# A change to a kernel

A Trainium2 kernel in raw Bass. Each change is traced through the code before it is run; then its result is given, and at the end why.

## The inputs

The reference program's inputs, by name, type and shape:

~~~text
x: float32 [6250, 256]
src: int32 [200000]
dst: int32 [200000]
L0_gnn_W1: float32 [256, 256]
L0_gnn_att_src1: float32 [4, 64]
L0_gnn_att_dst1: float32 [4, 64]
L0_gnn_b1: float32 [256]
L0_gnn_W2: float32 [256, 256]
L0_gnn_att_src2: float32 [1, 256]
L0_gnn_att_dst2: float32 [1, 256]
L0_gnn_b2: float32 [256]
L0_ffn_gate_w: float32 [256, 8]
L0_ffn_gate_b: float32 [8]
L0_ffn_W1: float32 [8, 256, 512]
L0_ffn_b1: float32 [8, 512]
L0_ffn_W2: float32 [8, 512, 256]
L0_ffn_b2: float32 [8, 256]
~~~

## The kernel

This version passes the check below. Parts that the changes do not touch are left out, as marked.

~~~python
import concourse.bass as bass
from concourse import mybir
from contextlib import ExitStack
F32 = mybir.dt.float32
I32 = mybir.dt.int32
BF16 = mybir.dt.bfloat16
U32 = mybir.dt.uint32
ALU = mybir.AluOpType
ACT = mybir.ActivationFunctionType
AX = mybir.AxisListType
RMAX = bass.bass_isa.ReduceOp.max
P = 128
N = 6250
E = 200000
D = 256
HEADS = 4
HID = 512
EXPERTS = 8
NT = -(-N // P)
LAST = N - (NT - 1) * P
# ... lines 21 to 27 left out
ITEMS = STEPS * ST
# ... lines 29 to 33 left out
SLOT_TILES = (2 * N + EXPERTS * (P - 1)) // P
SLOT_TILES += SLOT_TILES % 2
SLOTS = SLOT_TILES * P
class Done:
    def __init__(self, eng, sem, base=0):
        self.eng, self.sem, self.base, self.n = eng, sem, base, 0
    def then_wait(self, instruction, carrier=None, before=0):
        self.n += 1
        instruction.then_inc(self.sem, 1)
        self.eng.wait_ge(self.sem, self.base + self.n)
# ... lines 44 to 47 left out
        self.eng, self.ops, self.cell, self.sem = eng, vector_or_gpsimd, cell, sem
# ... lines 49 to 52 left out
def steps(eng, count, body, ways=2, peeled=1):
    for step in range(ways * peeled):
        body(step, step % ways, step // ways)
    tail = count - ways - count % ways
    with eng.Fori(peeled, tail // ways) as turn:
        for way in range(ways):
            body(turn * ways + way, way, turn)
    for step in range(tail, count):
        body(step, step % ways, step // ways)
def number(step):
    return isinstance(step, int)
def early(step):
    return number(step) and step < 2
def build(nc, x, src, dst, w1, a_src1, a_dst1, b1, w2, a_src2, a_dst2, b2,
          gate_w, gate_b, fw1, fb1, fw2, fb2, out):
    with ExitStack() as ctx:
        keep = Buffers(nc, ctx)
        k = keep.sb
        keep.ident = k("ident", [P, P], F32)
        keep.ones = k("ones", [P, P], F32)
        keep.cell = k("cell", [P, 4], F32)
        keep.col = k("col", [P, P], F32)
        keep.minus_node = k("minus_node", [P, 1], F32)
        keep.bank = [ctx.enter_context(nc.psum_tensor(f"bank{n}", [P, 512], F32)) for n in range(8)]
        keep.acc = k("acc", [P, NT + 1, D + HEADS], F32)
        dram = lambda name, shape, dt: nc.dram_tensor(name, shape, dt, kind="Internal").ap()
        keep.src_win = dram("src_windows", [WROWS, W], I32)
        keep.dst_win = dram("dst_windows", [WROWS, W], I32)
        keep.loc_row = dram("loc_row", [BLOCKS * P, W], BF16)
# ... lines 82 to 89 stand in the diff
            eb.src_idx = eb.sb("src_idx", [P, ITEMS, G], I32)
            eb.dst_loc = eb.sb("dst_loc", [P, ITEMS, G], F32)
            eb.tile_of = eb.sb("tile_of", [1, BLOCKS * P], I32)
            eb.sd = eb.sb("sd", [P, NT, 2 * HEADS], F32)
            eb.du = eb.sb("du", [P, NT + 1, 2 * HEADS], F32)
# ... lines 95 to 97 left out
            plan_phase(nc, keep, eb, src, dst)
            weights_phase(nc, keep, eb, 1, w1, a_src1, a_dst1, HEADS)
            project_phase(nc, keep, eb, 1, HEADS, x, None)
            shift_phase(nc, keep, eb, 1, HEADS)
            edge_phase(nc, keep, eb, 1, HEADS)
            weights_phase(nc, keep, eb, 2, w2, a_src2, a_dst2, 1)
            project_phase(nc, keep, eb, 2, 1, None, b1)
            shift_phase(nc, keep, eb, 2, 1)
            edge_phase(nc, keep, eb, 2, 1, clear=keep.sent)
        keep.clear_semaphores()
        with ExitStack() as ffn_ctx:
            fb = keep.within(ffn_ctx)
# ... lines 110 to 114 left out
            fb.pick = fb.sb("pick", [P, NT, 2], F32)
            fb.slot = fb.sb("slot", [P, 2, NT], I32)
# ... lines 117 to 122 left out
class Buffers:
# ... lines 124 to 128 left out
    def sb(self, name, shape, dt):
        return self.ctx.enter_context(self.nc.sbuf_tensor(name, shape, dt))
    def sem(self, name):
        self.sems.append(self.nc.alloc_semaphore(name=name))
        return self.sems[-1]
# ... lines 134 to 137 left out
def plan_phase(nc, kp, eb, src, dst):
    main = E // W
    rest = E - main * W
    with ExitStack() as ctx:
# ... lines 142 to 165 left out
        const_done = b.sem("const_done")
# ... lines 167 to 177 left out
        stored = b.sem("stored")
# ... lines 179 to 182 left out
        with nc.Block() as block:
            @block.gpsimd
            def _(pool):
                done = Done(pool, pool_done)
                done.then_wait(nc.gpsimd.memset(kp.ident[:, :], 0.0))
                nc.gpsimd.affine_select(out=kp.ident[:, :], in_=kp.ident[:, :], compare_op=ALU.not_equal, fill=1.0,
                                        base=0, pattern=[[-1, P]], channel_multiplier=1).then_inc(const_done, 1)
                nc.gpsimd.iota(kp.col[:, :], [[1, P]], base=0, channel_multiplier=0,
                               allow_small_or_imprecise_dtypes=True).then_inc(const_done, 1)
                nc.gpsimd.iota(kp.minus_node[:, :], [[0, 1]], base=0, channel_multiplier=-1,
                               allow_small_or_imprecise_dtypes=True).then_inc(const_done, 1)
                nc.gpsimd.iota(low[:, :], [[P, NT + 1]], base=0, channel_multiplier=0,
                               allow_small_or_imprecise_dtypes=True).then_inc(const_done, 1)
                nc.gpsimd.iota(item[:, :], [[P, BLOCKS]], base=0, channel_multiplier=1,
                               allow_small_or_imprecise_dtypes=True).then_inc(const_done, 1)
                pool.wait_ge(win_ready, 1)
                for blk in range(BLOCKS):
                    if blk >= 2:
                        pool.wait_ge(val_ready, 2 * (blk - 1))
                    for n, table in enumerate((kp.src_win, kp.dst_win)):
                        pool.indirect_dma_start(raw[:, blk % 2, n, :], None, table,
                                                bass.IndirectOffsetOnAxis(win_i[:, blk:blk + 1], 0)).then_inc(
# ... lines 205 to 237 left out
            def _(dve):
# ... lines 239 to 247 left out
                dve.wait_ge(const_done, 5)
# ... lines 249 to 264 left out
                done.then_wait(nc.vector.tensor_single_scalar(low_of[:, :], tile_f[:, :], float(P), ALU.mult))
# ... lines 266 to 272 left out
                done.then_wait(nc.vector.tensor_single_scalar(win_f[:, :], win_f[:, :], float(WROWS - 1), ALU.min))
# ... lines 274 to 286 left out
            def _(pe):
                pe.wait_ge(count_ready, 1)
                nc.tensor.matmul(kp.bank[0][:, 0:NT + 1], kp.ones[0:rows, :], count[:, :], start=True, stop=True
                                 ).then_inc(c_ready, 1)
                for blk in range(BLOCKS):
                    pe.wait_ge(val_ready, 2 * (blk + 1))
                    if blk >= 2:
                        pe.wait_ge(stored, 2 * G * (blk - 1))
                    for n in range(2):
                        for g in range(G):
                            last = nc.tensor.transpose(kp.bank[1 + 2 * (blk % 2) + n][:, g * P:(g + 1) * P],
                                                       val[:, blk % 2, n, g * P:(g + 1) * P], kp.ident[:, :])
                    last.then_inc(turned, 1)
            @block.scalar
            def _(act):
                for blk in range(BLOCKS):
                    act.wait_ge(turned, blk + 1)
                    few = min(P, ITEMS - blk * P)
                    for n, dest in enumerate((eb.src_idx, eb.dst_loc)):
                        for g in range(G):
                            nc.scalar.copy(dest[:, blk * P:blk * P + few, g],
                                           kp.bank[1 + 2 * (blk % 2) + n][:, g * P:g * P + few]).then_inc(stored, 1)
                act.wait_ge(stored, 2 * G * BLOCKS)
# ... lines 310 to 324 left out
            def _(sp):
                for c in range(2):
                    sp.dma_start(eb.wx[:, c, 0:D], w[c * P:(c + 1) * P, :]).then_inc(w_in, 16)
                sp.wait_ge(zeroed, 1)
                with nc.allow_non_contiguous_dma(reason="one column of attention weights per head"):
                    for n, vec in enumerate((a_src, a_dst)):
                        for h in range(heads):
                            for r0 in range(h * per, (h + 1) * per, min(per, P)):
                                c, p0, m = r0 // P, r0 % P, min(per, P)
                                sp.dma_start(a[p0:p0 + m, c, n * heads + h:n * heads + h + 1],
                                             vec[h:h + 1, r0 - h * per:r0 - h * per + m].rearrange("o m -> m o")
                                             ).then_inc(a_in, 16)
            @block.vector
            def _(dve):
                nc.vector.memset(a[:, :, :], 0.0).then_inc(zeroed, 1)
                dve.wait_ge(turned, 1)
                for c in range(2):
                    last = nc.vector.tensor_copy(wt[:, c, :], kp.bank[c][:, 0:D])
                last.then_inc(wt_ready, 1)
                dve.wait_ge(product, 1)
                for c in range(2):
                    last = nc.vector.tensor_copy(eb.wx[:, c, D:D + 2 * heads], kp.bank[2 + c][:, 0:2 * heads])
                last.then_inc(copied, 1)
                dve.wait_ge(copied, 1)
# ... lines 349 to 363 left out
def project_phase(nc, kp, eb, layer, heads, x, bias):
# ... lines 365 to 367 left out
    SETS = 4
    with ExitStack() as ctx:
# ... lines 370 to 380 left out
        x_in = [b.sem(f"x_in{j}_{layer}") for j in range(SETS)]
# ... lines 382 to 387 left out
        y_ready = b.sem(f"y_ready_{layer}")
# ... lines 389 to 398 left out
        with nc.Block() as block:
            @block.sync
            def _(sp):
                if bias is not None:
                    sp.dma_start(bias_b[:, :], bias.unsqueeze(0).to_broadcast([P, D])).then_inc(bias_in, 16)
                def load(t, way, turn):
                    if not number(t) or t >= SETS:
                        sp.wait_ge(y_ready, t - SETS + 1)
                    if number(t) and t == NT - 1:
                        sp.dma_start(xt[0:LAST, way, :], x[t * P:N, :]).then_inc(x_in[way], 16)
                    else:
                        sp.dma_start(xt[:, way, :], x[bass.ds(t * P, P), :]).then_inc(x_in[way], 16)
                if layer == 1:
                    sp.wait_ge(xt_zeroed, 1)
                    steps(sp, NT, load, SETS)
            @block.gpsimd
            def _(pool):
                def store(t, way, turn):
                    pool.wait_ge(kept, t + 1)
                    pool.dma_start(table[bass.ds(t * P, P), :], kp.acc[:, t, 0:R]).then_inc(table_out, 16)
                steps(pool, NT, store, SETS)
                pool.wait_ge(table_out, 16 * NT)
            @block.vector
            def _(dve):
# ... lines 423 to 425 left out
                def begin_norm(t, way, turn):
                    first.base, first.n = t * 2, 0
                    dve.wait_ge(x_in[way], (turn + 1) * 16)
# ... lines 429 to 432 left out
                def end_norm(t, way):
# ... lines 434 to 438 left out
                    nc.vector.tensor_scalar(y[:, way, :], xt[:, way, :], mv[:, way, 0:1], rs[:, way, 1:2],
                                            ALU.subtract, ALU.mult).then_inc(y_ready, 1)
# ... lines 441 to 448 left out
                def end_elu(t, way):
# ... lines 450 to 452 left out
                    nc.vector.scalar_tensor_tensor(y[:, way, :], neg[:, way, :], -1.0, pos[:, way, :], ALU.add,
                                                   ALU.add).then_inc(y_ready, 1)
                def keep(t, way):
# ... lines 456 to 461 left out
                def step(t, way, turn):
                    if not number(t) or t >= 1:
                        keep(t - 1, (way + 3) % SETS)
                    if not number(t) or t + 2 < NT:
                        begin(t + 2, (way + 2) % SETS, turn + (way + 2) // SETS)
                    if not number(t) or t + 1 < NT:
                        end(t + 1, (way + 1) % SETS)
# ... lines 469 to 485 left out
            def _(pe):
                def turn_tile(t, way):
                    pe.wait_ge(y_ready, t + 1)
# ... lines 489 to 502 left out
                def step(t, way, turn):
                    if not number(t) or t + 1 < NT:
                        turn_tile(t + 1, (way + 1) % SETS)
                    multiply(t, way)
# ... lines 507 to 509 left out
            def _(act):
                def halve(t, way):
# ... lines 512 to 515 left out
                    if not number(t) or t >= SETS:
                        act.wait_ge(y_ready, t - SETS + 1)
                    nc.scalar.activation(neg[:, way, :], xt[:, way, :], ACT.Relu, scale=-1.0).then_inc(act_done, 1)
                    nc.scalar.activation(pos[:, way, :], xt[:, way, :], ACT.Relu).then_inc(act_done, 1)
                    act.wait_ge(act_done, t * 2 + 2)
                    nc.scalar.activation(neg[:, way, :], neg[:, way, :], ACT.Exp, scale=-1.0).then_inc(halfway, 1)
# ... lines 522 to 526 left out
                def step(t, way, turn):
                    if not number(t) or t + 2 < NT:
                        halve(t + 2, (way + 2) % SETS)
                    if not number(t) or t + 1 < NT:
                        copy_turned(t + 1, (way + 1) % SETS)
# ... lines 532 to 535 left out
def shift_phase(nc, kp, eb, layer, heads):
    H = heads
    R = D + H
    with ExitStack() as ctx:
# ... lines 540 to 566 left out
        with nc.Block() as block:
            @block.gpsimd
            def _(pool):
# ... lines 570 to 575 left out
                with pool.If(is_wide > 0):
                    met.after_waits(0)
                    with pool.Fori(0, ITEMS) as i:
                        pool.wait_ge(idx_ready, i + 1)
                        met.after_waits(i + 1)
                        for g in range(G):
                            pool.indirect_dma_start(row[:, g, :], None, kp.table[layer - 1],
                                                    bass.IndirectOffsetOnAxis(idx[:, g:g + 1], 0)).then_inc(row_in, 16)
            @block.scalar
            def _(act):
                act.wait_ge(wide_ready, 1)
                is_wide = act.value_load(wide[0:1, 0:1], min_val=0, max_val=1)
                with act.If(is_wide > 0):
                    with act.Fori(0, ITEMS) as i:
                        act.wait_ge(taken, i + 1)
                        nc.scalar.copy(idx[:, :], eb.src_idx[:, i, :]).then_inc(idx_ready, 1)
                act.wait_ge(arg_ready, 1)
                nc.scalar.activation(ws[:, :, 0:H], z[:, :, 0:H], ACT.Exp).then_inc(ws_ready, 1)
            @block.tensor
            def _(pe):
                pe.wait_ge(wide_ready, 1)
                is_wide = pe.value_load(wide[0:1, 0:1], min_val=0, max_val=1)
                with pe.If(is_wide > 0):
                    with pe.Fori(0, ITEMS) as i:
                        pe.wait_ge(cand_ready, i + 1)
                        for g in range(G):
                            for h in range(H):
                                last = nc.tensor.transpose(kp.bank[g][:, h * P:(h + 1) * P], cand[:, g, h, :],
                                                           kp.ident[:, :])
                        last.then_inc(turned, 1)
            @block.vector
            def _(dve):
# ... lines 608 to 612 left out
                done.then_wait(nc.vector.tensor_tensor(ends[0:LAST, H:2 * H], ends[0:LAST, H:2 * H],
# ... lines 614 to 678 left out
def edge_phase(nc, kp, eb, layer, heads, clear=None):
# ... lines 680 to 682 left out
    SETS = 4
# ... lines 684 to 686 left out
    with ExitStack() as ctx:
        b = kp.within(ctx)
        idx = b.sb(f"idx_{layer}", [P, SETS, ST], I32)
# ... lines 690 to 707 left out
        summed = b.sem(f"rows_summed_{layer}")
        added = b.sem(f"sums_added_{layer}")
        weight = kp.bank[0][:, 0:ST * H].rearrange("p (n h) -> p n h", n=ST)
        col = kp.bank[1][:, 0:P]
        du_edge = kp.bank[1][:, P:P + ST * 2 * H].rearrange("p (n c) -> p n c", n=ST)
# ... lines 713 to 719 stand in the diff
            @block.sync
            def _(sp):
# ... lines 722 to 728 stand in the diff
                    step_rows = kp.loc_row[bass.ds(s * ST, ST), :]
                    sp.dma_start(loc[:, way, :], step_rows.rearrange("i w -> (i w)").unsqueeze(0).to_broadcast(
                        [P, ST * P])).then_inc(loc_in[way], 16)
                steps(sp, STEPS, load)
                if clear is not None:
                    sp.wait_ge(sent_zeroed, 16)
            @block.gpsimd
            def _(pool):
                freed = pool.alloc_register(f"pool_rows_freed_{layer}")
                pool.reg_mov(freed, ST)
                def gather(s, way, turn):
                    if not number(s):
                        rows_freed = pool.snap(freed, min_val=ST, max_val=ITEMS)
                    pool.wait_ge(idx_ready, s + 1)
                    if not number(s):
                        pool.wait_ge(summed, rows_freed)
                        pool.reg_add(freed, freed, ST)
                    elif s >= SETS:
                        pool.wait_ge(summed, (s - SETS + 1) * ST)
                    for n in range(ST):
                        pool.indirect_dma_start(rows[:, way, n, 0:R], None, table,
                                                bass.IndirectOffsetOnAxis(idx[:, way, n:n + 1], 0)).then_inc(
                                                    rows_in[way], 16)
                steps(pool, STEPS, gather, SETS)
            @block.scalar
            def _(act):
                def stage(s, way, turn):
                    if not number(s) or s >= SETS:
                        act.wait_ge(rows_in[way], turn * (16 * ST))
                    nc.scalar.copy(idx[:, way, :], eb.src_idx[:, bass.ds(s * ST, ST), 0]).then_inc(idx_ready, 1)
                def make_hit_t(s, way, pair):
                    act.wait_ge(loc_in[way % 2], (pair + 1) * 16)
# ... lines 761 to 767 left out
                    nc.scalar.activation(hit_t[:, way % 2, :, :].rearrange("p n e -> p (n e)"), gap[:, :], ACT.Relu,
                                         bias=kp.ones[:, 0:1], scale=-1.0).then_inc(hit_t_ready, 1)
                def weigh(s, way):
                    a = arg[:, way % 2, :, :]
                    act.wait_ge(arg_ready, s + 1)
                    nc.scalar.activation(a, a, ACT.Relu, scale=-1.0).then_inc(bounded, 1)
                    act.wait_ge(bounded, s + 1)
                    nc.scalar.activation(weight, a, ACT.Exp, scale=-1.0).then_inc(weight_ready, 1)
                    nc.scalar.activation(rows[:, way, :, D:D + H], a, ACT.Exp, scale=-1.0).then_inc(weight_ready, 1)
                def step(s, way, turn):
                    if not number(s) or s + 3 < STEPS:
                        stage(s + 3, (way + 3) % SETS, turn + (way + 3) // SETS)
                    if not number(s) or s + 2 < STEPS:
                        make_hit_t(s + 2, (way + 2) % SETS, turn * 2 + (way + 2) // 2)
                    if not number(s) or s + 1 < STEPS:
                        weigh(s + 1, (way + 1) % SETS)
# ... lines 784 to 790 left out
            def _(pe):
# ... lines 792 to 803 left out
                def sum_rows(s, way, chunks):
                    for n in chunks:
                        if n % PIECE == 0:
                            pe.wait_ge(scaled, s * PIECES + n // PIECE + 1)
                        if not number(s) or s * ST + n >= 4:
                            pe.wait_ge(added, s * ST + n - 3)
                        nc.tensor.matmul(sum_bank[n % 4][:, 0:R], hit[:, way, n, :], rows[:, way, n, 0:R],
                                         start=True, stop=True).then_inc(summed, 1)
                def step(s, way, turn):
                    sum_rows(s, way, range(0, 4))
                    if not number(s) or s + 2 < STEPS:
                        spread_du(s + 2, (way + 2) % SETS)
                    sum_rows(s, way, range(4, ST))
# ... lines 817 to 820 left out
            def _(dve):
# ... lines 822 to 834 left out
                def make_arg(s, way, turn, stage):
                    a = arg[:, way % 2, :, :]
                    if stage == 0:
                        dve.wait_ge(du_kept, s + 1)
                        dve.wait_ge(rows_in[way], (turn + 1) * (16 * ST))
                        nc.vector.tensor_tensor(a, rows[:, way, :, D:D + H], du_edge[:, :, 0:H], ALU.add
                                                ).then_inc(arg_done, 1)
                    if stage == 1:
                        dve.wait_ge(arg_done, s * 2 + 1)
                        nc.vector.scalar_tensor_tensor(a, a, SLOPE, a, ALU.mult, ALU.max).then_inc(arg_done, 1)
# ... lines 845 to 855 left out
                def add_sum(s, n):
                    t = dve.snap(t_regs[n], min_val=0, max_val=NT)
                    if not number(s) or s * ST + n > 0:
                        dve.wait_ge(added, s * ST + n)
                    dve.wait_ge(summed, s * ST + n + 1)
                    nc.vector.tensor_tensor(kp.acc[:, t, 0:R], kp.acc[:, t, 0:R], sum_bank[n % 4][:, 0:R], ALU.add
                                            ).then_inc(added, 1)
                def step(s, way, turn):
# ... lines 864 to 897 left out
                nc.vector.memset(zeros[:, :], 0.0).then_inc(zeros_ready, 1)
# ... lines 899 to 911 left out
                dve.wait_ge(added, ITEMS)
def route_norm_phase(nc, kp, fb, x, b2, gate_w, fw1, fw2, fb1, fb2):
    SETS = 4
    with ExitStack() as ctx:
        b = kp.within(ctx)
        xt = b.sb("mid_xt", [P, SETS, D], F32)
        mid = b.sb("mid_tile", [P, SETS, D], F32)
# ... lines 919 to 928 left out
        x_in = [b.sem(f"mid_x_in{j}") for j in range(SETS)]
# ... lines 930 to 936 left out
        y_ready = b.sem("mid_y_ready")
# ... lines 938 to 943 left out
        with nc.Block() as block:
            @block.sync
            def _(sp):
                sp.dma_start(bias_b[:, :], b2.unsqueeze(0).to_broadcast([P, D])).then_inc(small_in, 16)
                with nc.allow_non_contiguous_dma(reason="gate weights, 8 columns"):
                    sp.dma_start(gate[:, :, :], gate_w.rearrange("(c p) e -> p c e", p=P)).then_inc(small_in, 16)
                sp.wait_ge(zeroed, 1)
                def load(t, way, turn):
                    if not number(t) or t >= SETS:
                        sp.wait_ge(mid_ready, t - SETS + 1)
                    if number(t) and t == NT - 1:
                        sp.dma_start(xt[0:LAST, way, :], x[t * P:N, :]).then_inc(x_in[way], 16)
                    else:
                        sp.dma_start(xt[:, way, :], x[bass.ds(t * P, P), :]).then_inc(x_in[way], 16)
                steps(sp, NT, load, SETS)
            @block.gpsimd
            def _(pool):
                def store(t, way, turn):
                    pool.wait_ge(mid_ready, t + 1)
                    pool.dma_start(kp.mid[bass.ds(t * P, P), :], mid[:, way, :]).then_inc(mid_out[way], 16)
                steps(pool, NT, store, SETS)
                for way in range(SETS):
                    pool.wait_ge(mid_out[way], 16 * ((NT + SETS - 1 - way) // SETS))
            @block.vector
            def _(dve):
# ... lines 969 to 971 left out
                def begin(t, way, turn):
                    first.base, first.n = t * 3, 0
                    dve.wait_ge(x_in[way], (turn + 1) * 16)
                    if not number(t) or t >= SETS:
                        dve.wait_ge(y_kept, t - SETS + 1)
                        dve.wait_ge(turned, t - SETS + 1)
                        dve.wait_ge(mid_out[way], turn * 16)
                    first.then_wait(nc.vector.scalar_tensor_tensor(y[:, way, :], kp.acc[:, t, 0:D], share[:, t:t + 1]
                                                                   if number(t) else share[:, bass.ds(t, 1)],
                                                                   bias_b[:, :], ALU.mult, ALU.add))
                    nc.vector.tensor_tensor(mid[:, way, :], xt[:, way, :], y[:, way, :], ALU.add).then_inc(mid_ready, 1)
                    dve.wait_ge(mid_ready, t + 1)
                    first.then_wait(nc.vector.bn_stats(st[:, way, :], mid[:, way, :]), carrier=met, before=t)
# ... lines 985 to 987 left out
                def end(t, way):
# ... lines 989 to 991 left out
                    nc.vector.tensor_scalar(y[:, way, :], mid[:, way, :], mv[:, way, 0:1], rs[:, way, 1:2],
                                            ALU.subtract, ALU.mult).then_inc(y_ready, 1)
                def keep(t, way):
                    dve.wait_ge(product, t + 1)
                    nc.vector.tensor_single_scalar(fb.logits[:, t, :], kp.bank[2 + way % 2][:, 0:EXPERTS], 1.0,
                                                   ALU.mult).then_inc(kept, 1)
                def step(t, way, turn):
                    if not number(t) or t >= 1:
                        keep(t - 1, (way + 3) % SETS)
                    if not number(t) or t + 2 < NT:
                        begin(t + 2, (way + 2) % SETS, turn + (way + 2) // SETS)
                    if not number(t) or t + 1 < NT:
                        end(t + 1, (way + 1) % SETS)
# ... lines 1005 to 1018 left out
            def _(pe):
                def turn_tile(t, way):
                    pe.wait_ge(y_ready, t + 1)
# ... lines 1022 to 1036 left out
                def step(t, way, turn):
                    if not number(t) or t + 1 < NT:
                        turn_tile(t + 1, (way + 1) % SETS)
                    multiply(t, way)
# ... lines 1041 to 1044 left out
            def _(act):
# ... lines 1046 to 1048 left out
                act.dma_start(fb.b1[:, :, :], fb1.unsqueeze(0).to_broadcast([P, EXPERTS, HID])).then_inc(fb.loads, 16)
                act.dma_start(fb.b2[:, :, :], fb2.unsqueeze(0).to_broadcast([P, EXPERTS, D])).then_inc(fb.loads, 16)
# ... lines 1051 to 1053 left out
                def copy_turned(t, way):
                    act.wait_ge(y_ready, t + 1)
                    nc.scalar.copy(kp.acc[:, t, 0:D], y[:, way, :]).then_inc(y_kept, 1)
# ... lines 1057 to 1060 left out
                def step(t, way, turn):
                    if not number(t) or t + 2 < NT:
                        root(t + 2, (way + 2) % SETS)
                    if not number(t) or t + 1 < NT:
                        copy_turned(t + 1, (way + 1) % SETS)
# ... lines 1066 to 1070 left out
def route_phase(nc, kp, fb, gate_b):
    X = EXPERTS
    with ExitStack() as ctx:
# ... lines 1074 to 1086 left out
        n_i = b.sb("n_i", [P, X], I32)
        n_s = b.sb("n_s", [P, X], I32)
        last_tile = b.sb("last_tile", [P, X], F32)
        base = b.sb("base", [P, X], F32)
# ... lines 1091 to 1093 left out
        gb_in = b.sem("gate_bias_in")
        const_done = b.sem("route_const_done")
        dve_done = b.sem("route_dve_done")
        arg_ready = b.sem("gate_arg_ready")
        exp_ready = b.sem("gate_exp_ready")
        sel_ready = b.sem("selection_ready")
# ... lines 1100 to 1105 stand in the diff
                sp.dma_start(gb[:, :], gate_b.unsqueeze(0).to_broadcast([P, X])).then_inc(gb_in, 16)
            @block.gpsimd
            def _(pool):
                nc.gpsimd.iota(down[:, :], [[-1, X]], base=X, channel_multiplier=0,
                               allow_small_or_imprecise_dtypes=True).then_inc(const_done, 1)
                nc.gpsimd.iota(node[:, :], [[0, 1]], base=0, channel_multiplier=1,
# ... lines 1112 to 1123 stand in the diff
                act.wait_ge(arg_ready, 1)
                nc.scalar.activation(prob[:, :, :], tmp[:, :, :], ACT.Exp).then_inc(exp_ready, 1)
# ... lines 1126 to 1132 stand in the diff
                                 ).then_inc(ranked, 1)
            @block.vector
            def _(dve):
                done = Done(dve, dve_done)
                tt, ts = nc.vector.tensor_tensor, nc.vector.tensor_scalar
                over_e = lambda a: a.unsqueeze(2).to_broadcast([P, NT, X])
# ... lines 1139 to 1145 stand in the diff
                dve.wait_ge(exp_ready, 1)
                done.then_wait(nc.vector.tensor_reduce(top[:, :], prob[:, :, :], AX.X, ALU.add))
                done.then_wait(nc.vector.reciprocal(top[:, :], top[:, :]))
                done.then_wait(tt(prob[:, :, :], prob[:, :, :], over_e(top[:, :]), ALU.mult))
                for a in range(2):
                    done.then_wait(nc.vector.tensor_reduce(fb.pick[:, :, a], prob[:, :, :], AX.X, ALU.max))
                    done.then_wait(tt(tmp[:, :, :], prob[:, :, :], over_e(fb.pick[:, :, a]), ALU.is_equal))
                    done.then_wait(tt(tmp[:, :, :], tmp[:, :, :], over_t(down[:, :]), ALU.mult))
                    done.then_wait(nc.vector.tensor_reduce(top[:, :], tmp[:, :, :], AX.X, ALU.max))
                    done.then_wait(tt(one[:, a, :, :], over_t(down[:, :]), over_e(top[:, :]), ALU.is_equal))
                    if a == 0:
                        done.then_wait(nc.vector.scalar_tensor_tensor(prob[:, :, :], one[:, 0, :, :], -4.0,
                                                                      prob[:, :, :], ALU.mult, ALU.add))
                done.then_wait(tt(tmp[:, :, :], one[:, 0, :, :], one[:, 1, :, :], ALU.add))
                done.then_wait(ts(node[:, :], node[:, :], float(LAST), None, ALU.is_lt))
                ts(tmp[:, NT - 1, :], tmp[:, NT - 1, :], node[:, 0:1], None, ALU.mult).then_inc(sel_ready, 1)
# ... lines 1162 to 1167 left out
                done.then_wait(ts(n_f[:, :], cum[:, NT - 1, :], float(P - 1), None, ALU.add))
# ... lines 1169 to 1173 left out
                done.then_wait(tt(base[:, :], last_tile[:, :], n_f[:, :], ALU.subtract))
                done.then_wait(ts(base[:, :], base[:, :], float(P), None, ALU.mult))
                done.then_wait(tt(cum[:, :, :], cum[:, :, :], tot[:, :, :], ALU.subtract))
                done.then_wait(tt(cum[:, :, :], cum[:, :, :], over_t(base[:, :]), ALU.add))
                done.then_wait(tt(cum[:, :, :].rearrange("p t e -> p (t e)"),
                                  cum[:, :, :].rearrange("p t e -> p (t e)"), kp.bank[0][:, 0:NT * X], ALU.add))
                for a in range(2):
                    done.then_wait(tt(tmp[:, :, :], cum[:, :, :], one[:, a, :, :], ALU.mult))
                    done.then_wait(nc.vector.tensor_reduce(slot_f[:, a, :], tmp[:, :, :], AX.X, ALU.add))
                nc.vector.tensor_copy(fb.slot[:, :, :], slot_f[:, :, :]).then_inc(slots_ready, 1)
                done.then_wait(tt(past[:, :, :], last_tile[0:1, :].unsqueeze(1).to_broadcast([1, P, X]),
                                  kp.col[0:1, :].unsqueeze(2).to_broadcast([1, P, X]), ALU.is_le))
# ... lines 1186 to 1196 stand in the diff
        ye = b.sb("ye", [P, 2, D], F32)
        x_in = [b.sem(f"xe_in{j}") for j in range(2)]
        x_turned = b.sem("xe_turned")
        xet_ready = b.sem("xet_ready")
        up_done = b.sem("up_done")
        hid_ready = b.sem("hid_biased")
        gelu_ready = b.sem("gelu_ready")
        h_turned = b.sem("hid_turned")
# ... lines 1205 to 1210 stand in the diff
            @block.sync
            def _(sp):
# ... lines 1213 to 1226 stand in the diff
            def _(pe):
                def expert(k):
                    return pe.value_load(fb.expert_of[0:1, bass.ds(k, 1)], min_val=0, max_val=EXPERTS - 1)
                def turn_x(k, j, pair):
                    pe.wait_ge(x_in[j], (pair + 1) * 16)
                    if not early(k):
                        pe.wait_ge(xet_ready, k - 1)
                    for c in range(2):
                        last = nc.tensor.transpose(kp.bank[j][:, c * P:(c + 1) * P], xe[:, j, c * P:(c + 1) * P],
                                                   kp.ident[:, :])
                    last.then_inc(x_turned, 1)
                def up(k, j, pair):
# ... lines 1239 to 1246 left out
                def turn_h(k, j, pair):
# ... lines 1248 to 1254 left out
                def down(k, j, pair):
                    pe.wait_ge(hidt_ready, k + 1)
                    if not early(k):
                        pe.wait_ge(y_ready, k - 1)
# ... lines 1259 to 1267 left out
                def step(k, j, pair):
                    if not number(k) or k + 1 < T:
                        up(k + 1, 1 - j, pair + j)
                    if not number(k) or k + 2 < T:
                        turn_x(k + 2, j, pair + 1)
                    turn_h(k, j, pair)
                    if not number(k) or k >= 1:
                        down(k - 1, 1 - j, pair - 1 + j)
                steps(pe, T, step, peeled=2)
                down(T - 1, 1, T // 2 - 1)
            @block.vector
            def _(dve):
                def expert(k):
                    return dve.value_load(fb.expert_of[0:1, bass.ds(k, 1)], min_val=0, max_val=EXPERTS - 1)
# ... lines 1282 to 1292 left out
                    nc.vector.tensor_copy(hidt[:, j, :], kp.bank[4 + j][:, :]).then_inc(hidt_ready, 1)
                def bias_y(k, j, pair):
                    e = expert(k)
                    dve.wait_ge(down_done, k + 1)
                    if not early(k):
# ... lines 1298 to 1312 stand in the diff
                def copy_x(k, j):
                    act.wait_ge(x_turned, k + 1)
                    if not early(k):
                        act.wait_ge(up_done, k - 1)
                    nc.scalar.copy(xet[:, j, :], kp.bank[j][:, 0:D]).then_inc(xet_ready, 1)
# ... lines 1318 to 1322 left out
                def step(k, j, pair):
                    gelu(k, j)
                    if not number(k) or k + 2 < T:
                        copy_x(k + 2, j)
                steps(act, T, step)
# ... lines 1328 to 1383 stand in the diff
        'L0_ffn_b1', 'L0_ffn_W2', 'L0_ffn_b2']
def kernel(**inputs):
    import numpy as _np
    import concourse.bacc as _bacc
    from concourse import mybir as _mybir
# ... lines 1389 to 1399 left out
~~~

## The check

Each version is built for the chip and then run in the instruction-level simulator with its race detector on. The run must end, and the outputs must be finite and agree with the reference within bounds. A version can fail by a data race, a semaphore race, a deadlock, NaN or inf, wrong values, a read of memory that it has not written, or a refusal by the build. The simulator fills memory that was never written with NaN and refuses most reads of bytes that still belong to an earlier tile.

## Change 1, to the kernel above

~~~diff
--- before.py
+++ after.py
@@ -82,8 +82,8 @@
         keep.tile_row = dram("tile_row", [BLOCKS, P], I32)
         keep.table = [dram("table1", [NT * P, D + HEADS], F32), dram("table2", [NT * P, D + 1], F32)]
         keep.mid = dram("mid_x", [NT * P, D], F32)
-        keep.sent = dram("sent", [SLOTS, D], F32)
-        keep.back = dram("back", [SLOTS, D], F32)
+        keep.sent = dram("sent", [SLOTS, D + 1], F32)
+        keep.back = dram("back", [(2 * NT + SLOT_TILES) * P, D], F32)
         keep.expert_row = dram("expert_row", [1, P], I32)
         with ExitStack() as edge_ctx:
             eb = keep.within(edge_ctx)
@@ -713,7 +713,7 @@
         du_bank = kp.bank[2:4]
         du_kept = b.sem(f"du_kept_{layer}")
         sum_bank = kp.bank[4:8]
-        zeros = b.sb(f"zeros_{layer}", [P, D], F32)
+        zeros = b.sb(f"zeros_{layer}", [P, D + 1], F32)
         zeros_ready = b.sem(f"zeros_ready_{layer}")
         sent_zeroed = b.sem(f"sent_zeroed_{layer}")
         with nc.Block() as block:
@@ -722,7 +722,7 @@
                 if clear is not None:
                     sp.wait_ge(zeros_ready, 2)
                     sp.dma_start(clear.rearrange("(n p) d -> p n d", p=P),
-                                 zeros[:, :].unsqueeze(1).to_broadcast([P, SLOT_TILES, D])).then_inc(sent_zeroed, 16)
+                                 zeros[:, :].unsqueeze(1).to_broadcast([P, SLOT_TILES, D + 1])).then_inc(sent_zeroed, 16)
                 def load(s, way, turn):
                     if not early(s):
                         sp.wait_ge(gap_ready, s - 1)
@@ -1100,6 +1100,8 @@
         ranked = b.sem("ranked")
         slots_ready = b.sem("slots_ready")
         tokens_sent = b.sem("tokens_sent")
+        home = b.sb("home", [P, NT], F32)
+        homes_ready = b.sem("homes_ready")
         with nc.Block() as block:
             @block.sync
             def _(sp):
@@ -1112,12 +1114,15 @@
                                allow_small_or_imprecise_dtypes=True).then_inc(const_done, 1)
                 nc.gpsimd.affine_select(out=lower[:, :], in_=kp.ones[:, :], compare_op=ALU.is_gt, fill=0.0,
                                         base=0, pattern=[[1, P]], channel_multiplier=-1).then_inc(const_done, 1)
+                nc.gpsimd.iota(home[:, :], [[P, NT]], base=SLOT_TILES * P, channel_multiplier=1,
+                               allow_small_or_imprecise_dtypes=True).then_inc(const_done, 1)
                 pool.wait_ge(slots_ready, 1)
-                for t in range(NT):
-                    few = LAST if t == NT - 1 else P
-                    for a in range(2):
+                for a in range(2):
+                    pool.wait_ge(homes_ready, a + 1)
+                    for t in range(NT):
+                        few = LAST if t == NT - 1 else P
                         pool.indirect_dma_start(kp.sent, bass.IndirectOffsetOnAxis(fb.slot[0:few, a, t:t + 1], 0),
-                                                kp.acc[0:few, t, 0:D], None).then_inc(tokens_sent, 16)
+                                                kp.acc[0:few, t, 0:D + 1], None).then_inc(tokens_sent, 16)
                 pool.wait_ge(tokens_sent, 16 * 2 * NT)
             @block.scalar
             def _(act):
@@ -1126,7 +1131,7 @@
             @block.tensor
             def _(pe):
                 pe.wait_ge(sel_ready, 1)
-                pe.wait_ge(const_done, 3)
+                pe.wait_ge(const_done, 4)
                 sel = tmp[:, :, :].rearrange("p t e -> p (t e)")
                 nc.tensor.matmul(kp.bank[0][:, 0:NT * X], lower[:, :], sel, start=True, stop=True)
                 nc.tensor.matmul(kp.bank[1][:, 0:NT * X], kp.ones[:, :], sel, start=True, stop=True
@@ -1139,7 +1144,8 @@
                 over_t = lambda a: a.unsqueeze(1).to_broadcast([P, NT, X])
                 nc.vector.memset(zero[:, :], 0.0)
                 dve.wait_ge(gb_in, 16)
-                dve.wait_ge(const_done, 3)
+                dve.wait_ge(const_done, 4)
+                nc.vector.tensor_copy(kp.acc[:, 0:NT, D], home[:, :]).then_inc(homes_ready, 1)
                 done.then_wait(tt(fb.logits[:, :, :], fb.logits[:, :, :], over_t(gb[:, :]), ALU.add))
                 done.then_wait(nc.vector.tensor_reduce(top[:, :], fb.logits[:, :, :], AX.X, ALU.max))
                 tt(tmp[:, :, :], fb.logits[:, :, :], over_e(top[:, :]), ALU.subtract).then_inc(arg_ready, 1)
@@ -1186,11 +1192,18 @@
                 done.then_wait(nc.vector.tensor_reduce(exp_f[:, :], past[:, :, :], AX.X, ALU.add))
                 done.then_wait(ts(exp_f[:, :], exp_f[:, :], float(X - 1), None, ALU.min))
                 done.then_wait(nc.vector.tensor_copy(fb.expert_of[:, :], exp_f[:, :]))
+                dve.wait_ge(tokens_sent, 16 * NT)
+                nc.vector.tensor_single_scalar(kp.acc[:, 0:NT, D], home[:, :], float(NT * P), ALU.add
+                                               ).then_inc(homes_ready, 1)
 def expert_phase(nc, kp, fb):
     HC = HID // P
+    RING = 4
     with ExitStack() as ctx:
         b = kp.within(ctx)
-        xe = b.sb("xe", [P, 2, D], F32)
+        xe = b.sb("xe", [P, 2, D + 1], F32)
+        home = b.sb("xe_home", [P, RING], I32)
+        spare = b.sb("spare_home", [P, SLOT_TILES], F32)
+        spare_ready = b.sem("spare_home_ready")
         xet = b.sb("xet", [P, 2, D], F32)
         hid = b.sb("hid", [P, 2, HID], F32)
         hidt = b.sb("hidt", [P, 2, HID], F32)
@@ -1205,6 +1218,8 @@
         hidt_ready = b.sem("hidt_ready")
         down_done = b.sem("down_done")
         y_ready = b.sem("ye_ready")
+        home_ready = b.sem("home_ready")
+        mid_in = b.sem("mid_back_in")
         y_out = [b.sem(f"ye_out{j}") for j in range(2)]
         T = SLOT_TILES
         with nc.Block() as block:
@@ -1213,14 +1228,35 @@
                 def load(k, j, pair):
                     if not early(k):
                         sp.wait_ge(x_turned, k - 1)
+                        sp.wait_ge(home_ready, k - 1)
                     sp.dma_start(xe[:, j, :], kp.sent[bass.ds(k * P, P), :]).then_inc(x_in[j], 16)
-                steps(sp, T, load)
+                def load_both(t, j, pair):
+                    load(t, j, pair)
+                    sp.dma_start(kp.acc[:, t, 0:D], kp.mid[bass.ds(t * P, P), :]).then_inc(mid_in, 16)
+                steps(sp, NT, load_both)
+                load(NT, NT % 2, NT // 2)
+                with sp.Fori((NT + 1) // 2, (T - NT - 1) // 2) as pair:
+                    for j in range(2):
+                        load(pair * 2 + j, j, pair)
+                sp.wait_ge(mid_in, 16 * NT)
             @block.gpsimd
             def _(pool):
-                def store(k, j, pair):
-                    pool.wait_ge(y_ready, k + 1)
-                    pool.dma_start(kp.back[bass.ds(k * P, P), :], ye[:, j, :]).then_inc(y_out[j], 16)
-                steps(pool, T, store)
+                due = pool.alloc_register("pool_output_due")
+                pool.reg_mov(due, RING + 1)
+                nc.gpsimd.iota(spare[:, :], [[P, SLOT_TILES]], base=0, channel_multiplier=1,
+                               allow_small_or_imprecise_dtypes=True).then_inc(spare_ready, 1)
+                def store(k, way, turn):
+                    if not number(k):
+                        y_due = pool.snap(due, min_val=RING, max_val=T)
+                    pool.wait_ge(home_ready, k + 1)
+                    if number(k):
+                        pool.wait_ge(y_ready, k + 1)
+                    else:
+                        pool.wait_ge(y_ready, y_due)
+                        pool.reg_add(due, due, 1)
+                    pool.indirect_dma_start(kp.back, bass.IndirectOffsetOnAxis(home[:, way:way + 1], 0),
+                                            ye[:, way % 2, :], None).then_inc(y_out[way % 2], 16)
+                steps(pool, T, store, RING)
                 for j in range(2):
                     pool.wait_ge(y_out[j], 16 * (T // 2))
             @block.tensor
@@ -1298,15 +1334,29 @@
                         dve.wait_ge(y_out[j], pair * 16)
                     nc.vector.tensor_tensor(ye[:, j, :], kp.bank[6 + j][:, 0:D], fb.b2[:, e, :], ALU.add
                                             ).then_inc(y_ready, 1)
+                def find_home(k, way, turn):
+                    j, pair = way % 2, turn * 2 + way // 2
+                    dve.wait_ge(x_in[j], (pair + 1) * 16)
+                    if not number(k) or k >= RING:
+                        dve.wait_ge(y_out[j], (pair - 1) * 16)
+                    nc.vector.tensor_scalar(home[:, way:way + 1], xe[:, j, D:D + 1],
+                                            spare[:, k:k + 1] if number(k) else spare[:, bass.ds(k, 1)], None, ALU.max
+                                            ).then_inc(home_ready, 1)
+                dve.wait_ge(spare_ready, 1)
+                find_home(0, 0, 0)
+                find_home(1, 1, 0)
                 dve.wait_ge(fb.loads, 16 * (2 * EXPERTS + 2))
                 bias_h(0, 0)
-                def step(k, j, pair):
+                def step(k, way, turn):
+                    j, pair = way % 2, turn * 2 + way // 2
                     if not number(k) or k + 1 < T:
                         bias_h(k + 1, 1 - j)
                     copy_h(k, j)
                     if not number(k) or k >= 1:
                         bias_y(k - 1, 1 - j, pair - 1 + j)
-                steps(dve, T, step, peeled=2)
+                    if not number(k) or k + 2 < T:
+                        find_home(k + 2, (way + 2) % RING, turn + (way + 2) // RING)
+                steps(dve, T, step, RING)
                 bias_y(T - 1, 1, T // 2 - 1)
             @block.scalar
             def _(act):
@@ -1328,56 +1378,49 @@
 def combine_phase(nc, kp, fb, out):
     with ExitStack() as ctx:
         b = kp.within(ctx)
-        SETS = 4
+        SETS = 7
         got = b.sb("got", [P, SETS, 2, D], F32)
-        mid = b.sb("mid", [P, SETS, D], F32)
         got_in = [b.sem(f"got_in{j}") for j in range(SETS)]
-        mid_in = [b.sem(f"mid_in{j}") for j in range(SETS)]
+        weighed = b.sem("second_weighed")
         added = b.sem("first_added")
         ready = b.sem("out_ready")
-        stored = [b.sem(f"out_stored{j}") for j in range(SETS)]
+        stored = b.sem("out_stored")
         few = lambda t: LAST if number(t) and t == NT - 1 else P
         at = lambda t, rows: slice(t * P, t * P + rows) if number(t) else bass.ds(t * P, P)
         with nc.Block() as block:
-            @block.gpsimd
-            def _(pool):
-                for t in range(NT):
-                    j = t % SETS
-                    if t >= SETS:
-                        pool.wait_ge(ready, t - SETS + 1)
-                    for a in range(2):
-                        pool.indirect_dma_start(got[0:few(t), j, a, :], None, kp.back,
-                                                bass.IndirectOffsetOnAxis(fb.slot[0:few(t), a, t:t + 1], 0)
-                                                ).then_inc(got_in[j], 16)
             @block.sync
             def _(sp):
                 def load(t, j, turn):
                     if not number(t) or t >= SETS:
-                        sp.wait_ge(stored[j], turn * 16)
-                    sp.dma_start(mid[0:few(t), j, :], kp.mid[at(t, few(t)), :]).then_inc(mid_in[j], 16)
+                        sp.wait_ge(ready, t - SETS + 1)
+                    for a in range(2):
+                        sp.dma_start(got[0:few(t), j, a, :], kp.back[bass.ds((t + a * NT + SLOT_TILES) * P, few(t)), :]).then_inc(got_in[j], 16)
                 steps(sp, NT, load, SETS)
+            @block.gpsimd
+            def _(pool):
+                def store(t, j, turn):
+                    pool.wait_ge(ready, t + 1)
+                    pool.dma_start(out[at(t, few(t)), :], kp.acc[0:few(t), t, 0:D]).then_inc(stored, 16)
+                for t in range(NT):
+                    store(t, t % SETS, t // SETS)
+                pool.wait_ge(stored, 16 * NT)
             @block.scalar
             def _(act):
-                def store(t, j, turn):
-                    act.wait_ge(ready, t + 1)
-                    act.dma_start(out[at(t, few(t)), :], mid[0:few(t), j, :]).then_inc(stored[j], 16)
-                steps(act, NT, store, SETS)
-                for j in range(SETS):
-                    act.wait_ge(stored[j], 16 * ((NT + SETS - 1 - j) // SETS))
+                def weigh(t, j, turn):
+                    act.wait_ge(got_in[j], (turn + 1) * 32)
+                    nc.scalar.activation(got[0:few(t), j, 1, :], got[0:few(t), j, 1, :], ACT.Copy,
+                                         scale=fb.pick[0:few(t), t, 1:2]).then_inc(weighed, 1)
+                steps(act, NT, weigh, SETS)
             @block.vector
             def _(dve):
                 def add(t, j, turn):
-                    n = few(t)
-                    m = mid[0:n, j, :]
+                    m = kp.acc[0:few(t), t, 0:D]
                     dve.wait_ge(got_in[j], (turn + 1) * 32)
-                    dve.wait_ge(mid_in[j], (turn + 1) * 16)
-                    nc.vector.tensor_scalar(got[0:n, j, 0, :], got[0:n, j, 0, :], fb.pick[0:n, t, 0:1], None,
-                                            ALU.mult).then_inc(added, 1)
-                    dve.wait_ge(added, t * 2 + 1)
-                    nc.vector.scalar_tensor_tensor(got[0:n, j, 0, :], got[0:n, j, 1, :], fb.pick[0:n, t, 1:2],
-                                                   got[0:n, j, 0, :], ALU.mult, ALU.add).then_inc(added, 1)
-                    dve.wait_ge(added, t * 2 + 2)
-                    nc.vector.tensor_tensor(m, m, got[0:n, j, 0, :], ALU.add).then_inc(ready, 1)
+                    nc.vector.scalar_tensor_tensor(m, got[0:few(t), j, 0, :], fb.pick[0:few(t), t, 0:1], m, ALU.mult, ALU.add
+                                                   ).then_inc(added, 1)
+                    dve.wait_ge(weighed, t + 1)
+                    dve.wait_ge(added, t + 1)
+                    nc.vector.tensor_tensor(m, m, got[0:few(t), j, 1, :], ALU.add).then_inc(ready, 1)
                 steps(dve, NT, add, SETS)
 _INS = ['x', 'src', 'dst', 'L0_gnn_W1', 'L0_gnn_att_src1', 'L0_gnn_att_dst1', 'L0_gnn_b1', 'L0_gnn_W2',
         'L0_gnn_att_src2', 'L0_gnn_att_dst2', 'L0_gnn_b2', 'L0_ffn_gate_w', 'L0_ffn_gate_b', 'L0_ffn_W1',
~~~

### Trace

1. Inventory, in the diff's order.
- `build`: `sent` rows grow to D+1; `back` grows to `(2*NT+SLOT_TILES)*P` rows.
- `edge_phase`: `zeros` and the clearing DMA widen to D+1.
- `route_phase`: new `home` iota and `homes_ready`; `const_done` waits go from 3 to 4; the sends become a-major and carry column D of `kp.acc`; Vector rewrites that column between the two halves.
- `expert_phase`: `xe` widens; `home` ring of 4, `spare`, `home_ready` and `mid_in` are new; SP loads are split into `load_both`, one single load and a hand-written `Fori`; stores become indirect; Vector gains `find_home`.
- `combine_phase`: SETS = 7, plain loads of `back`, ScalarE weighs the second copy, Vector adds into `kp.acc`, Pool stores.

2. Constants. NT = ceil(6250/128) = 49 and LAST = 6250 - 6144 = 106. SLOT_TILES = (12500+1016)//128 = 105, made even: 106. SLOTS = 13568. `back` has 204*128 = 26112 rows. Home values run from 13568 to 13568+6271 for a = 0 and 6272 higher for a = 1, so the top is 26111, within bounds. All are exact in fp32.

3. Does the widened clear match? The DRAM view is [128, 106, 257], and `zeros` broadcasts to `[P, SLOT_TILES, D + 1]`. The shapes agree. A slot that receives no token therefore holds 0 in column D. The code between lines 899 and 911 is left out; `memset(zeros[:, :], 0.0)` covers the new column.

4. Route phase: can column D change under a send? The first write comes after `dve.wait_ge(const_done, 4)`, and the printed increments (`down`, `lower`, `home`, plus the `node` iota whose ending is left out) fit 3+1. Pool waits `slots_ready` and `homes_ready` 1, then issues 49 sends. Vector waits `tokens_sent` for 16*49 = 784. Pool cannot issue a 50th send before `homes_ready` 2, so 784 means that all 49 have landed. The Trainium skill on DMA says only the full 16 per transfer means landed data, and here the total is full with no later transfer in flight. The rewrite to home+6272 is ordered both ways. No cycle: `slots_ready` comes before that wait in Vector's program.

5. Expert phase, `find_home`. For k = 0, Vector waits `x_in[0]` 16 and `spare_ready`, then takes max(xe column D, k*128+p). Real homes are at least 13568 and spare rows at most 13567, so padding goes to its own rows. For k = 4: way 0, turn 1, j = 0, pair 2, wait `y_out[0]` 16, which is store 0, the previous reader of `home[:, 0]`. Could store 2 supply part of those 16? Store 2 needs `y_ready` 3 from `bias_y(2)`, issued in Vector's step 3, while `find_home(4)` stands in step 2. Program order closes it.

6. Reuse of `xe`. `load(k)` waits `x_turned` k-1 and `home_ready` k-1, so tile k-2 has been both transposed and read by `find_home`. Both readers of a slot are covered.

7. Pool's register. `due` starts at 5, and the first symbolic store is k = 4, which needs `y_ready` 5. With `steps(pool, 106, store, 4)`, tail = 106-4-2 = 100, and `Fori(1, 25)` covers 4..99; the last six are Python steps. `due` advances once a store. Correct.

8. What does `Fori(a, b)` mean: an end or a number of turns? `steps` answers. For count 49 and ways 2, tail = 49-2-1 = 46 and the loop is `Fori(1, 23)`, followed by `range(46, 49)`. With b as exclusive end, turns 1..22 give steps 2..45, then 46, 47, 48: each once. With b as a count, turns 1..23 would reach step 47 and repeat 46 and 47. The ways = 4 case agrees: `Fori(1, 11)` gives 4..43 and then 44..48. So b is the exclusive end.

9. SP loads under that reading. `steps(sp, NT, load_both)` loads tiles 0..48. `load(NT, NT % 2, NT // 2)` loads tile 49 with j = 1, pair 24. Then comes `sp.Fori((NT + 1) // 2, (T - NT - 1) // 2)`: start 50//2 = 25, end (106-50)//2 = 28. Turns 25, 26 and 27 load tiles 50..55. The remaining tiles run to 105, which needs end 53; 28 is the number of turns remaining, not the end. After the loop SP only has `sp.wait_ge(mid_in, 16 * NT)`. Tiles 56..105 are never loaded.

10. Who waits for them? Tile 56 has j = 0, pair 28. `turn_x` waits `x_in[0]` for 29*16 = 464. Even tiles 0..54 are 28 loads, so the semaphore ends at 448. No other printed line increments `x_in`. `find_home(56)` on Vector, in step 54, waits for the same 464. PE's `steps(pe, T, ...)`, ScalarE's `copy_x`, and Pool's `steps(pool, T, store, RING)` all run over T = 106. PE stops in step 54 at `turn_x(56)`, Vector at `find_home(56)`, Pool at `home_ready` 57. No engine can move.

11. Could the removed load call have been replaced elsewhere? The old `steps(sp, T, load)` is the only removed loader, and its replacement is the three pieces of step 9. Nothing else writes `xe`.

12. Remaining places, briefly. The `mid` loads overwrite `kp.acc` columns 0..D-1 after Pool waited for `tokens_sent` 16*2*49, so the sends are over. Combine: SETS = 7 gives tail 42 and `Fori(1, 6)`, covering 7..41 and then 42..48. `got` is 7*2*256*4 = 14336 bytes against the former 12288 for `got` and `mid`, a small growth. `add` waits for `weighed` t+1 and `added` t+1 before reading both, and `load` waits for `ready` t-6 before reusing a slot. The ScalarE Copy with a [P,1] scale is an operand form that the skill's ScalarE page allows. No earlier fault stands out.

13. Weighing. No race or refusal was found that would come ahead of the expert phase. The missing 50 loads are certain on every schedule: `x_in[0]` stays at 448 while 464 is awaited. The forecast is a hang in the expert phase at tile 56.

Verdict before the run: it deadlocks (chance of passing: 3 in 100).

### Result

The version deadlocked.

~~~text
DeadlockException: Deadlock detected!
simulate(): machine quiescent with 5 timeline(s) still parked — deadlock:
  The program has branches, so an instruction said to be still to come may never run.
  Core 0: PE is stuck at I-11837 (EventSemaphore, just before kernel.py:1271): xe_in0 (Sem135) is 448 and must be >= 464. Everything found on this core that adds to it has run; SP I-11387 (DMACopy, kernel.py:1232) is the last in program order.
  Core 0: SP is stuck at I-12857 (EventSemaphore, just before kernel.py:1397): barrier_Pool_Activation_PE_DVE_SP_release (Sem97) is 0 and must be >= 1. PL I-12860 (EventSemaphore, just before kernel.py:1403) would add 4, but comes 37 instructions after I-11449, where PL is stuck; 1 more instruction would add to it.
  Core 0: DVE is stuck at I-12457 (EventSemaphore, just before kernel.py:1329): hid_turned (Sem142) is 54 and must be >= 55. PE I-11847 (Matmult, kernel.py:1288) adds 1 on each pass of its loop, and PE is stuck in that loop at I-11837; 3 more instructions would add to it.
  Core 0: ACT is stuck at I-12828 (EventSemaphore, just before kernel.py:1367): xe_turned (Sem137) is 56 and must be >= 57. PE I-11839 (Matmult, kernel.py:1271) adds 1 on each pass of its loop, and PE is stuck in that loop at I-11837; 1 more instruction would add to it.
  Core 0: PL is stuck at I-11449 (RegisterAlu, just before kernel.py:1257): ye_ready (Sem145) is 53 and must be >= 54. DVE I-12360 (TensorTensor, kernel.py:1335) adds 1 on each pass of its loop, and DVE is stuck in that loop at I-12457; 10 more instructions would add to it.
~~~

## Trying a fix

Steps 8 to 10 found it. PE's xe_in0 at 448, with 464 awaited, is the missing load of tile 56. The second bound of sp.Fori must be the exclusive end, T // 2, that is 53. No other printed loop has the slip.

~~~diff
--- before.py
+++ after.py
@@ -1236,5 +1236,5 @@
                 steps(sp, NT, load_both)
                 load(NT, NT % 2, NT // 2)
-                with sp.Fori((NT + 1) // 2, (T - NT - 1) // 2) as pair:
+                with sp.Fori((NT + 1) // 2, T // 2) as pair:
                     for j in range(2):
                         load(pair * 2 + j, j, pair)
~~~

Turns 25 to 52 now load tiles 50 to 105 once each, so both xe_in semaphores end at 53*16 = 848, the last value awaited. Each added load still waits for xe_turned and home_ready. No space is added. The remaining risk is the combine phase, which has not yet run: its seven sets, its scaled copy on ScalarE and its stores from kp.acc. Its printed waits and row ranges agree, so a pass is likely. Chance of passing: 91 in 100.

The patched version passed the check.

The run confirms that the expert phase now ends and that the combine phase, which the failing run never reached, passes in the simulator. It proves none of the other hunks alone, and the patched version was not run on a chip. The patch cures the fault: it corrects one loop bound, adds no wait and gives up no overlap and no part of the change. The printed lines show no other place to mend.

## Why change 1 failed

The rule comes from the code: the second argument of `Fori` is an exclusive end, because only that reading makes `steps` visit each step once. A loop that starts above zero therefore needs its end there, not the number of turns still to run. Before the change `steps(sp, T, load)` derived that end itself and loaded every tile.

A chip would hang too (not run): the loads are absent from the program, and the Trainium skill's page on hangs lists unsatisfiable semaphore waits as a cause.

The trace in hindsight. The forecast before the first run was right. Steps 8 to 10 decided it, by the exclusive end, the last tile loaded and the semaphore total.

Step 10 is false in two places. "Vector at `find_home(56)`": Vector is parked earlier in step 54, on `hid_turned` 54 against 55, likely in `copy_h(54)`, whose wait is left out. "Pool at `home_ready` 57": `find_home(55)` has run, so `home_ready` can reach 56, and Pool is parked at store 53 on `ye_ready` 53 against 54.

Step 4 is false where it says that the ending of the `node` iota is left out: it is the first line of the hunk at 1112 and adds 1 to `const_done`, so all four increments are printed and its conclusion stands. Step 3 leaned on lines left out around the zeroing. The patched version keeps the widened rows, the `home` ring, the `due` register and the seven-set combine, and its pass bears out the conclusions of steps 3 to 7 and 12 for the simulator only. The trace named no second fault, and none showed.

To carry over. When one loop helper is replaced by a hand-written `Fori` that starts above zero, derive from the helper whether the second argument is an end or a count, then list the first and last tile loaded and compare the semaphore total with the consumers' last wait.
